# A change to a kernel

A Trainium2 kernel in raw Bass. Each change is traced through the code before it is run; then its result is given, and at the end why.

## The inputs

From the reference program:

~~~python
kernel_name = 'mk_prb_d1_jaxref_r4_38bd3c'
_drawn_inputs = setup_inputs
def setup_inputs(seed: int=0):
    np.random.seed(seed)
    _w = jnp.asarray
    def _L0_attn_setup():
        import jax, jax.numpy as jnp
        import numpy as np
        K_FACTOR = 0.5
        key = jax.random.key(seed)
        k1, k2, k3, k4 = jax.random.split(key, 4)
        B, S, H, I = (1, 512, 1024, 2752)
        x = jax.random.normal(k1, (B, S, H), dtype=jnp.float32)
        w_gate = jax.random.normal(k2, (I, H), dtype=jnp.float32) * 0.02
        w_up = jax.random.normal(k3, (I, H), dtype=jnp.float32) * 0.02
        w_down = jax.random.normal(k4, (H, I), dtype=jnp.float32) * 0.02
        return {'x': x, 'w_gate': w_gate, 'w_up': w_up, 'w_down': w_down}
    _L0_attn_in = _L0_attn_setup()
    def _L0_ffn_setup():
        import jax, jax.numpy as jnp
        import numpy as np
        HID, INT, LAT, NE, K = (1024, 2048, 512, 8, 2)
        LN_EPS = 1e-05
        def _layernorm(x, gamma, beta):
            mu = jnp.mean(x, axis=-1, keepdims=True)
            var = jnp.var(x, axis=-1, keepdims=True)
            return (x - mu) * jax.lax.rsqrt(var + LN_EPS) * gamma + beta
        key = jax.random.key(seed)
        ks = jax.random.split(key, 8)
        s = lambda d: 1.0 / np.sqrt(d)
        return {'hidden_states': jax.random.normal(ks[0], (4, 512, HID), jnp.float32), 'gate_w': jax.random.normal(ks[1], (HID, NE), jnp.float32) * s(HID), 'up_w': jax.random.normal(ks[2], (HID, INT), jnp.float32) * s(HID), 'down_w': jax.random.normal(ks[3], (INT, HID), jnp.float32) * s(INT), 'fc1_w': jax.random.normal(ks[4], (HID, LAT), jnp.float32) * s(HID), 'fc2_w': jax.random.normal(ks[5], (LAT, HID), jnp.float32) * s(LAT), 'expert_w': jax.random.normal(ks[6], (LAT, LAT), jnp.float32), 'ln_gamma': jnp.ones((HID,), jnp.float32), 'ln_beta': jnp.zeros((HID,), jnp.float32)}
    _L0_ffn_in = _L0_ffn_setup()
    _d = {'L0_attn_x': _L0_attn_in['x'], 'L0_attn_w_gate': _L0_attn_in['w_gate'], 'L0_attn_w_up': _L0_attn_in['w_up'], 'L0_attn_w_down': _L0_attn_in['w_down'], 'L0_ffn_gate_w': _L0_ffn_in['gate_w'], 'L0_ffn_up_w': _L0_ffn_in['up_w'], 'L0_ffn_down_w': _L0_ffn_in['down_w'], 'L0_ffn_fc1_w': _L0_ffn_in['fc1_w'], 'L0_ffn_fc2_w': _L0_ffn_in['fc2_w'], 'L0_ffn_expert_w': _L0_ffn_in['expert_w'], 'L0_ffn_ln_gamma': _L0_ffn_in['ln_gamma'], 'L0_ffn_ln_beta': _L0_ffn_in['ln_beta']}
    _x0 = _d['L0_attn_x']
    _d['L0_attn_x'] = jax.random.normal(jax.random.fold_in(jax.random.key(seed), 1), (4, 512, 1024), dtype=_x0.dtype)
    del _x0
    return _d
def setup_inputs(seed=0):
    import zlib
    import numpy as np
    out = dict(_drawn_inputs(seed))
    spreads = {'L0_ffn_ln_gamma': (1.0, 0.2), 'L0_ffn_ln_beta': (0.0, 0.1)}
    factors = {}
    for name, (base, spread) in spreads.items():
        noise = np.random.default_rng([zlib.crc32(name.encode()), seed]).standard_normal(out[name].shape)
        drawn = base * np.exp(spread * noise) if base else spread * noise
        out[name] = jnp.asarray(drawn.astype(out[name].dtype))
    for name, factor in factors.items():
        out[name] = (out[name] * factor).astype(out[name].dtype)
    return out
~~~

## The kernel

This version passes the check below. Parts that the changes do not touch are left out, as marked.

~~~python
from collections import namedtuple
from contextlib import ExitStack
import numpy as np
import concourse.bass as bass
from concourse import mybir
F32 = mybir.dt.float32
F32R = mybir.dt.float32r
I32 = mybir.dt.int32
U8 = mybir.dt.uint8
BF16 = mybir.dt.bfloat16
I16 = mybir.dt.int16
ALU = mybir.AluOpType
ACT = mybir.ActivationFunctionType
AX = mybir.AxisListType
P = 128
N = 512
TOKENS, HID = 2048, 1024
GATED, SHARED, LATENT, EXPERTS = 2752, 2048, 512, 8
KEPT = GATED - GATED // 2
EPS = 1e-5
TILES = N // P
BLOCKS = TOKENS // N
HK = HID // P
HALF = HK // 2
LK = LATENT // P
GK = -(-GATED // P)
LAST = GATED - (GK - 1) * P
PAD = P - LAST
assert PAD == LAST
GC = -(-GATED // N)
TAIL = GATED - (GC - 1) * N
SC = SHARED // N
RING = 6
EXTRA = 4
RAW = 4
LAG = 4
BITS = 31
COUNTS = 6
NEAR = 3
# ... lines 40 to 52 stand in the diff
_tail = (("gate", GC - 1), HK)
_middle = [(("latent", 0), HK), (("hidden", 0), HK), (("hidden", 1), HK),
           (("routed", 0), LK), (("routed", 1), LK), (("shared", 0), HK), (("shared", 1), HK),
# ... lines 56 to 61 stand in the diff
def _first_pair(p):
    found = []
    for n in range(4 * HALF):
# ... lines 65 to 73 stand in the diff
                source = ("mixed", p, k, int(right[1]) - 1)
            else:
                source = (PAIRS[p][int(right[2]) - 1], k + HALF * (int(right[1]) - 1))
            found.append(Granule(("fast", p), HALF * q + k, ("fast", p, q), range(2), k == 0, k == HALF - 1, source))
    return found
def _plain(name, n):
    return [Granule(name, k, name, range(TILES), k == 0, k == n - 1, (name, k)) for k in range(n)]
class Plan:
    def __init__(self, b):
        later = b > 0
        found = _plain(*_tail) if later else []
        for p in range(FAST[b] if later else FIRST_PAIRS):
            found += _fast_pair(p) if later else _first_pair(p)
# ... lines 87 to 99 stand in the diff
        for m, g in enumerate(found):
            self.start.setdefault(g.key, m)
            if g.closes:
# ... lines 103 to 111 stand in the diff
        self.read_up_at = {end[key] + (2 if key[1] in (0, GROUPS[-1]) else LAG): key for key in end if key[0] == "up"}
        if later:
# ... lines 114 to 119 left out
            self.signs_at = {end["fast", p, q] + FAST_LAG + 3: (p, q) for p in range(UP_PAIR) for q in (5, 6)}
# ... lines 121 to 146 stand in the diff
        else:
# ... lines 148 to 150 left out
            self.turned_at.update({out0 + c: [c] for c in range(AHEAD, GK)})
# ... lines 152 to 157 stand in the diff
        self.turn_tokens_at = {out1 + TURN_AFTER[t] + LAG: t for t in range(TILES)}
# ... lines 159 to 163 left out
TURN_LEAD = 5
FIRST_SEARCH = 76
# ... lines 166 to 171 stand in the diff
AT = {bm: g for g, bm in enumerate(STREAM)}
FIRST = [("token", 0), ("token", 1), ("weights", 0), ("token", 2), ("token", 3), ("weights", 1)]
FIRST_AT, _m = {}, 0
# ... lines 175 to 179 left out
def bank_of(b, key):
    if key[0] == "fast":
        _, p, q, j = key
# ... lines 183 to 189 stand in the diff
    return 4 * PLANS[b].sets[key[:2]] + key[2]
def tokens_after(b, m):
    k = m - PLANS[b].out1
    return TURN_AFTER.index(k) if k in TURN_AFTER and b + 1 < BLOCKS else None
FILLED, USE, USED = {}, {}, []
_uses, _used = list(FIRST_USES), 0
for _b, _m in STREAM:
# ... lines 197 to 207 left out
def filled(b, key):
    return FILLED[b, key]
def emptied(b, key):
    bank, use = USE[b, key]
    return bank, 1 + use + 1
def granule_read(eng, granule_used, bank_filled, g):
    b, m = STREAM[g]
    granule = PLANS[b].granules[m]
# ... lines 216 to 219 left out
HIGH_FROM = {"latent": 0, "hidden": LK, "turn": LK + SC * TILES, "token": LK + SC * TILES + GK}
# ... lines 221 to 229 stand in the diff
NS = TILES - NV
# ... lines 231 to 233 left out
assert NEAR == 3
# ... lines 235 to 253 stand in the diff
        _next = (_s + 1) % RING
    SLOT.append(_s)
    BEFORE.append(_last.get(_s))
    _last[_s] = _g
# ... lines 258 to 262 left out
_stores, _last, _raws = [0] * RING, {}, [0] * (2 * RAW)
for _m, _g in enumerate(FIRST_PLAN.granules):
    _stores[SLOT[_m]] += _g.source in LOADED_AGAIN
    STORES.append(_stores[SLOT[_m]])
    _s = _m % (2 * RAW) if _g.step[0] == "pair" else _m % RAW
    RAW_SLOT.append(_s)
    RAW_BEFORE.append(_last.get(_s))
    _last[_s] = _m
# ... lines 271 to 279 left out
OWN_LOADS = {at + i: (n, i) for n, at in OWN_FROM.items() for i in range(4)}
# ... lines 281 to 289 stand in the diff
    _g = PLANS[_b].granules[_m]
# ... lines 291 to 301 left out
# ... lines 302 to 307 stand in the diff
MAG_STEPS = (GC - 1) + 4
SETTLES = 9
def searched(k):
    return 3 if k < 0 else 3 + NV + 2 + k * (NV + SETTLES)
PICKED = searched(COUNTS - 1) + NV + 3
SEARCHES = PICKED + 2 * TILES + 9
def program(nc, x, w_gate, w_up, w_down, up_w, down_w, fc1_w, expert_w, fc2_w, gamma, beta, routed_w, y):
    ctx = ExitStack()
    with ctx:
        def sb(name, shape, dt):
            return ctx.enter_context(nc.sbuf_tensor(name, shape, dt))
        def over(name, shape, dt, offset):
            return nc.alloc_sbuf_tensor_at(name, shape, dt, offset=offset)
        def sem(name):
            return ctx.enter_context(nc.semaphore(name))
        split_w = nc.dram_tensor("split_w", (FIRST_PLAN.count, P, 2, N), F32, kind="Internal").ap()
        mixed_w = nc.dram_tensor("mixed_w", (len(PAIRS) * HALF, 4, P, N), F32, kind="Internal").ap()
# ... lines 325 to 328 left out
        u_at = a_at + size
        rows_at = u_at + size
# ... lines 331 to 333 left out
        acc = over("acc", [P, TILES, HID], F32, acc_at)
# ... lines 335 to 338 left out
        hidden = [over(f"hidden{i}", [P, HK, N], F32R, u_at + i * HK * N * 4) for i in range(2)]
# ... lines 340 to 342 left out
        latent = [first_latent] + [later_latent] * (BLOCKS - 1)
# ... lines 344 to 360 left out
        a11 = [over(f"a11_{j}", [P, HALF, P], F32, signs_at + 4 * j * N) for j in range(2)]
# ... lines 362 to 367 stand in the diff
# ... lines 368 to 406 left out
        banks = [ctx.enter_context(nc.psum_tensor(f"bank{i}", [P, N], F32)) for i in range(8)]
# ... lines 408 to 417 left out
        spilled = [sem(f"spilled{i}") for i in range(4)]
# ... lines 419 to 426 left out
# ... lines 427 to 432 stand in the diff
# ... lines 433 to 435 left out
        bank_filled = sem("bank_filled")
        bank_emptied = [sem(f"bank_emptied{i}") for i in range(8)]
        operand_hi = sem("operand_hi")
# ... lines 439 to 443 left out
        search = sem("search")
        counted = sem("counted")
# ... lines 446 to 453 left out
        masked = sem("masked")
# ... lines 455 to 461 left out
        def words_of(source):
            (kind, i), k = source
            if kind in ("gate", "up"):
                width = N if i < GC - 1 else TAIL + EXPERTS + TAIL
                src = w_gate if kind == "gate" else w_up
                return src[k * P:(k + 1) * P, i * N:i * N + width], width
            if kind == "latent":
                return fc1_w[k * P:(k + 1) * P, :], N
            if kind == "hidden":
                return up_w[k * P:(k + 1) * P, i * N:(i + 1) * N], N
            if kind == "routed":
                return routed_w[k * P:(k + 1) * P, i * N:(i + 1) * N], N
            if kind == "shared":
                k += HK * (i // 2)
                return down_w[k * P:(k + 1) * P, i % 2 * N:(i % 2 + 1) * N], N
            k = CHUNKS[k]
            return w_down[k * P:(k + 1) * P, i * N:(i + 1) * N], N
# ... lines 479 to 503 left out
        def _(sp):
# ... lines 505 to 529 left out
            def load_own_mix(n, i):
# ... lines 531 to 533 left out
                src, width = words_of((PAIRS[p][i // 2], k + i % 2 * HALF))
                sp.dma_start(own[:, i, :], src).then_inc(own_loaded, 16)
# ... lines 536 to 541 stand in the diff
                sp.dma_start(gamma_all[:, :], gamma.to_broadcast([P, HID])).then_inc(consts_loaded, 16)
                sp.dma_start(beta_all[:, :], beta.to_broadcast([P, HID])).then_inc(consts_loaded, 16)
# ... lines 544 to 546 left out
            def load_back(b, c):
                sp.wait_ge(spilled[c], 16 * b)
                sp.dma_start(prod[:, 4 * c:4 * c + 4, :, :], spilled_u[c]).then_inc(up_back[c], 16)
            def load_slot(g):
# ... lines 551 to 563 stand in the diff
                        sp.wait_ge(late_stored, 64 * (n - FIRST_MIXES + 1))
                    sp.dma_start(slot_of(g)[:, 1, :].bitcast(F32), mixed_w[n, MIX_PLACE[i]]).then_inc(slot_loaded[SLOT[g]], 16)
# ... lines 566 to 592 left out
            def other_loads(b, m):
# ... lines 594 to 599 left out
                if b == 0 and m in OWN_LOADS:
# ... lines 601 to 618 stand in the diff
                    if m == plan.out1 + LAG + 2 + t:
# ... lines 620 to 655 left out
        def _(pool):
# ... lines 657 to 670 left out
            def sum_lo(b, i, j):
                columns = slice(j * P, (j + 1) * P)
                pool.wait_ge(summed, 8 * (b - 1) + 4 * j + 4)
                pool.wait_ge(sums_hi, sum_count(b, i, j))
# ... lines 675 to 680 stand in the diff
                pool.wait_ge(late_loaded, 64 * (n - FIRST_MIXES + 1))
                pool.tensor_tensor(b11, b12, b11, ALU.subtract).then_inc(late_mixes, 1)
                pool.tensor_tensor(b12, b22, b12, ALU.subtract).then_inc(late_mixes, 1)
# ... lines 684 to 687 left out
            for b in range(BLOCKS):
                plan = PLANS[b]
                for m in range(plan.count):
# ... lines 691 to 704 left out
                    if b and POOL_LO[g] > POOL_LO[g - 1]:
                        pool.wait_ge(mixed_hi, MIXED[g])
                        pool.tensor_tensor(slot_of(g)[:, 1, :], slot_of(g)[:, 1, :].bitcast(F32), slot_of(g)[:, 0, :],
                                           ALU.subtract).then_inc(pool_lo, 1)
# ... lines 709 to 714 stand in the diff
                        n = i % 2 * TILES + t
                        pool.tensor_tensor(squares[:, n, :], squares[:, n, :], squares[:, n, :],
                                           ALU.mult).then_inc(squared, 1)
# ... lines 718 to 736 left out
        def _(act):
            def split(m):
                width = width_of(FIRST_PLAN.granules[m])
                raw_here(act, m)
                slot_free(act, m)
                act.activation(slot_of(m)[:, 0, 0:width], raw_of(m)[:, 0:width], ACT.Copy).then_inc(hi_ready, 1)
# ... lines 743 to 745 left out
            def count(b, k, n, t):
                act.wait_ge(search, b * SEARCHES + searched(k))
                if b or k >= 0 or n:
                    act.wait_ge(counted, (b * (COUNTS + 1) + k + 1) * NS + n)
                if k < 0:
                    act.activation(junk_s[:, :, :], mag[:, :, t, :], ACT.Copy,
                                   accum_out=cnt[:, t:t + 1]).then_inc(counted, 1)
                else:
                    act.activation(junk_s[:, :, :], mag[:, :, t, :], ACT.Sign, scale=-1.0,
                                   bias=tried[:, 0, t:t + 1], accum_out=cnt[:, t:t + 1]).then_inc(counted, 1)
# ... lines 756 to 774 left out
            def read_fast(b, p, q):
                c, d = (name[1] for name in PAIRS[p])
                for j in range(2):
                    key = ("fast", p, q, j)
                    bank, value = emptied(b, key)
                    if q == 0:
                        act.wait_ge(bank_filled, filled(b, key))
                        act.activation(results_of(PAIRS[p][0])[:, :, j, :],
                                       banks[bank][:, :].rearrange("p (k n) -> p k n", n=P),
                                       ACT.Copy).then_inc(bank_emptied[bank], 1)
                    if q in (2, 4, 5, 6) and PAIRS[p][q in (4, 5)][0] == "gate":
                        chunk, t = {2: (c, j), 4: (d, j), 5: (d, 2 + j), 6: (c, 2 + j)}[q]
# ... lines 787 to 792 stand in the diff
# ... lines 793 to 855 left out
            for b in range(BLOCKS):
                plan = PLANS[b]
                for m in range(plan.count):
# ... lines 859 to 861 left out
                    if plan.granules[m].source[0] == "mixed":
                        act.wait_ge(slot_loaded[SLOT[g]], 16 * LOADS[g])
                        act.activation(slot_of(g)[:, 0, :], slot_of(g)[:, 1, :].bitcast(F32),
                                       ACT.Copy).then_inc(mixed_hi, 1)
# ... lines 866 to 873 stand in the diff
# ... lines 874 to 895 left out
        def _(pe):
# ... lines 897 to 927 left out
            def fast_granule(b, m):
# ... lines 929 to 944 stand in the diff
                        parts = [part[:, row, t * P:(t + 1) * P] for part in tok]
                    last = product(banks[bank_of(b, (*granule.key, j))][:, :], parts, right,
# ... lines 947 to 1031 left out
        def _(dve):
# ... lines 1033 to 1090 left out
            def mix_own(n):
# ... lines 1092 to 1095 left out
                dve.tensor_tensor(b12, b22, b12, ALU.subtract).then_inc(own_mixes, 1)
                dve.wait_ge(own_mixes, at + 1)
# ... lines 1098 to 1103 stand in the diff
                    key = ("fast", p, q, j)
                    bank, value = emptied(b, key)
                    words = banks[bank][:, :].rearrange("p (k n) -> p k n", n=P)
# ... lines 1107 to 1150 left out
            def read_step(b, name):
# ... lines 1152 to 1166 left out
                for t in range(TILES):
# ... lines 1168 to 1170 left out
                    if kind == "latent":
# ... lines 1172 to 1178 stand in the diff
                        dve.scalar_tensor_tensor(out=acc[:, t, cols], in0=banks[bank][:, :], scalar=route[:, t:t + 1],
# ... lines 1180 to 1392 left out
            for b in range(BLOCKS):
                plan = PLANS[b]
                for m in range(plan.count):
# ... lines 1396 to 1400 left out
                    if VECTOR_LOS[g] > (VECTOR_LOS[g - 1] if g else 0):
# ... lines 1402 to 1408 stand in the diff
# ... lines 1409 to 1439 left out
# ... lines 1440 to 1446 stand in the diff
                            inverse(TILES + 8 * b + t, t)
# ... lines 1448 to 1485 left out
~~~

## The check

Each version is built for the chip and then run in the instruction-level simulator with its race detector on. The run must end, and the outputs must be finite and agree with the reference within bounds. A version can fail by a data race, a semaphore race, a deadlock, NaN or inf, wrong values, a read of memory that it has not written, or a refusal by the build. The simulator fills memory that was never written with NaN and refuses most reads of bytes that still belong to an earlier tile.

## Change 1, to the kernel above

~~~diff
--- before.py
+++ after.py
@@ -40,13 +40,20 @@
 AIM = KEPT - 1 - NEAR
 ROUND = 1.5 * 2 ** 23
 PAIRS = [(("gate", 0), ("gate", 1)), (("gate", 2), ("gate", 3)), (("gate", GC - 2), ("up", GC - 2)),
-         (("up", 0), ("up", 1)), (("up", 2), ("up", 3))]
+         (("up", 0), ("up", 1)), (("up", 2), ("up", 3)),
+         (("shared", 0), ("shared", 1)), (("shared", 2), ("shared", 3))]
 FAST = [0, 5, 5, 5]
+WIDE = [False, False, True, True]
+SHARED_PAIRS = [5, 6]
 FIRST_PAIRS = 2
 UP_PAIR, SPILLED = 2, (3, 4)
 PRODUCTS = ["A11 B11", "S2 T2", "A12 B21", "S1 T1", "S4 B22", "S3 T3", "A22 T4"]
+SHARED_PRODUCTS = ["A11 B11", "S3 T3", "A12 B21", "A22 T4", "S1 T1", "S2 T2", "S4 B22"]
+SHARED_TARGETS = {"A11 B11": (11, 12, 21, 22), "S3 T3": (21, 22), "A12 B21": (11,), "A22 T4": (21,),
+                  "S1 T1": (12, 22), "S2 T2": (12, 21, 22), "S4 B22": (12,)}
 PRODUCT_BANK = [[4, 6, 0, 2, 4, 6, 0], [2, 4, 6, 4, 6, 0, 2], [4, 6, 0, 4, 6, 0, 2],
-                [4, 6, 0, 4, 6, 0, 2], [4, 6, 0, 4, 6, 0, 2]]
+                [4, 6, 0, 4, 6, 0, 2], [4, 6, 0, 4, 6, 0, 2],
+                [0, 2, 6, 4, 0, 2, 6], [0, 2, 6, 4, 0, 2, 6]]
 FAST_LAG = 6
 VECTOR_LO = "A22 T4"
 Granule = namedtuple("Granule", "step k key tiles opens closes source")
@@ -56,6 +63,7 @@
            (("hidden", 2), HK), (("hidden", 3), HK)]
 _last = [(("shared", 2), HK), (("shared", 3), HK), *((("up", c), HK) for c in range(GC - 2)), (("out", 0), GK),
          (("out", 1), GK)]
+_WIDE_STEPS = [*_middle[:2], *_middle[3:5], _middle[2], SHARED_PAIRS[0], *_middle[7:9], SHARED_PAIRS[1], *_last[-2:]]
 _later = [*_middle[1:3], _middle[0], *_middle[5:], *_last[:2], *_middle[3:5], *_last[-2:]]
 GROUPS = [GC - 2, GC - 1, *range(GC - 2)]
 CHUNKS = [c for g in GROUPS for c in range(4 * g, min(4 * g + 4, GK))]
@@ -65,9 +73,11 @@
         name, k = PAIRS[p][n % 4 // 2], n // 4 + n % 2 * HALF
         found.append(Granule(("pair", p), n, name, range(TILES), k == 0, n // 4 == HALF - 1 and n % 2 == 1, (name, k)))
     return found
+def products(p):
+    return SHARED_PRODUCTS if p in SHARED_PAIRS else PRODUCTS
 def _fast_pair(p):
     found = []
-    for q, product in enumerate(PRODUCTS):
+    for q, product in enumerate(products(p)):
         right = product.split()[1]
         for k in range(HALF):
             if right[0] == "T":
@@ -87,13 +97,21 @@
         steps = _later
         if not later:
             steps = [_tail, (("gate", GC - 2), HK), *_middle, (("up", GC - 2), HK), *_last]
+        wide = self.wide = WIDE[b]
         for step in steps:
             found += _plain(*step)
-        if later:
+        if wide:
+            found = found[:-sum(n for _, n in steps)]
+            for step in _WIDE_STEPS:
+                found += _fast_pair(step) if step in SHARED_PAIRS else _plain(*step)
+            steps = [step for step in _WIDE_STEPS if step not in SHARED_PAIRS]
+        elif later:
             at = [m for m, g in enumerate(found) if g.step in (("shared", 2), ("shared", 3))]
             found[at[0]:at[-1] + 1] = [found[m] for m in sorted(at, key=lambda m: (found[m].k // HALF, m))]
         self.sets = {_tail[0]: 0, **{("gate", c): c % 2 for c in range(2 * FIRST_PAIRS)}}
         self.sets.update({name: s % 2 for s, (name, n) in enumerate(steps, 1 if later else 0)})
+        if wide:
+            assert [self.sets[name] for name, n in steps] == [1, 0, 1, 0, 1, 0, 1, 0, 1]
         self.granules = found
         self.count = len(found)
         self.start, self.end = {}, {}
@@ -103,9 +121,12 @@
                 self.end[g.key] = m
         self.out0, self.out1 = (self.start[key] for key in (("out", 0), ("out", 1)))
         end, out0, out1 = self.end, self.out0, self.out1
-        ups = end[("shared", 3)] + 1
+        self.units_at, self.early_sum_at, self.units_hi_at, self.early_hi_at = {}, {}, {}, {}
+        self.late_hi_at, self.units_lo_at, self.units_cut_at = {}, {}, {}
+        shared_end = end["fast", SHARED_PAIRS[1], 6] if wide else end[("shared", 3)]
+        ups = shared_end + 1
         self.read_at = {end[key] + LAG: key for key in end if key[0] in ("gate", "latent", "routed", "shared")}
-        if later:
+        if later and not wide:
             for i in range(2):
                 del self.read_at[end["routed", i] + LAG]
                 self.read_at[end["routed", i] + 2] = ("routed", i)
@@ -121,26 +142,57 @@
             self.signs_at[end["fast", UP_PAIR, 6] + FAST_LAG + 3] = (UP_PAIR, 6)
             first, second = (end["fast", p, 6] for p in SPILLED)
             self.up_signs_at = {first + FAST_LAG + 2: 0, first + FAST_LAG + 4: 1, second + 4: 2, second + 5: 3}
+            if wide:
+                for p in SHARED_PAIRS:
+                    done = end["fast", p, 6]
+                    self.fast_at.update({end["fast", p, q] + FAST_LAG: (p, q) for q in range(5)})
+                    self.fast_at.update({done: (p, 5), done + 1: (p, 6)})
+                for n, p in enumerate(SHARED_PAIRS):
+                    even, odd = (end[("hidden", 2 * n + i)] for i in range(2))
+                    begun = self.start[("hidden", 2 * n + 1)]
+                    self.units_cut_at.update({even + 2: (n, 0), odd + 8: (n, 1)})
+                    self.units_at.update({even + 2: (n, 0), odd + 1: (n, 1)})
+                    self.early_sum_at[begun + 2] = n
+                    self.units_hi_at.update({begun + 3: (n, 0), odd + 8: (n, 1)})
+                    self.early_hi_at[begun + 4] = n
+                    self.late_hi_at[odd + 9] = n
+                    self.units_lo_at.update({begun + 5: (n, "early"), odd + 8: (n, "A12"), odd + 10: (n, "A22"),
+                                             odd + 12: (n, "S1"), odd + 15: (n, "S2"), odd + 19: (n, "S4")})
+            self.norm_load = shared_end + 1 if wide else last + 12
             self.spill_at = {first + FAST_LAG + 3: 0, first + FAST_LAG + 5: 1, second + 6: 2, second + 7: 3}
         first = last + 7 if later else FIRST_SEARCH
         steps_at = [first + (4 if later else 8) * k for k in range(COUNTS + 2)]
+        if wide:
+            steps_at = [last + 6 + 7 * k // 2 for k in range(COUNTS + 2)]
+            first = steps_at[0]
         self.mean_at = self.search_from = first
         self.search_at = {m: k for k, m in enumerate(steps_at[1:COUNTS + 1])}
-        self.search_end = steps_at[COUNTS + 1] + 3 * TILES + 1
-        self.pick_at = {steps_at[COUNTS + 1] + 3 * t: t for t in range(TILES)}
-        self.pick_from = steps_at[COUNTS + 1]
+        self.pick_from = self.start[("hidden", 2)] + 1 if wide else steps_at[COUNTS + 1]
+        self.search_end = self.pick_from + (2 if wide else 3) * TILES + 1
+        self.pick_at = {self.pick_from + (2 if wide else 3) * t: t for t in range(TILES)}
         self.count_at = {first: -1, **self.search_at}
         order = [GC - 1, 1, 0, 3, 2, 4] if later else [0, 1, 2, 3, GC - 1, 4]
         self.signs_before = {c: i + (i > order.index(GC - 1)) for i, c in enumerate(order)}
-        self.back_at = end[("shared", 3)] if later else None
-        read = {("up", c): self.back_at + 4 + 3 * c for c in range(4)} if later else {}
+        self.back_at = {}
+        if wide:
+            self.back_at = {end["fast", SHARED_PAIRS[1], 3]: [0], shared_end: [1], out0 + 1: [2], out0 + 3: [3]}
+            read = {("up", c): out0 + at - 1 for c, at in enumerate((-1, 3, 6, 9))}
+        elif later:
+            self.back_at = {shared_end: range(4)}
+            read = {("up", c): shared_end + 4 + 3 * c for c in range(4)}
+        else:
+            read = {}
         read.update({key: end[key] + LAG for key in end})
         self.mask_at = {max(self.search_end + 1 + i, read.get(("up", g), 0) + 1): g
                         for i, g in enumerate(GROUPS[:-1])}
-        self.mask_at[out0 + 5 if later else out0 + 3] = GROUPS[-1]
+        self.mask_at[out0 + 9 if wide else out0 + 5 if later else out0 + 3] = GROUPS[-1]
         self.gated_at = {out0 - TURN_LEAD + c: c for c in range(GK)}
+        if wide:
+            for c in range(6):
+                del self.gated_at[out0 - TURN_LEAD + c]
+            self.gated_at.update({self.search_end + 3 + c: c for c in range(6)})
         if later:
-            self.turns_after = {out0 + at: turns for at, turns in LATER_TURNS.items()}
+            self.turns_after = {out0 + at: turns for at, turns in (WIDE_TURNS if wide else LATER_TURNS).items()}
             self.turned_at = {m + 2: turns for m, turns in self.turns_after.items()}
             self.turns_after.update({out0 + i - 4: [i] for i in range(LATER_AHEAD, GK)})
             self.turned_at.update({out0 + i: [i] for i in range(LATER_AHEAD, GK)})
@@ -152,6 +204,8 @@
         assert len(self.mask_at) == GC
         self.read_hidden_at = {end[("hidden", i)] + LAG: ("hidden", i) for i in range(SC)}
         self.hidden_at = {end[("hidden", i)] + LAG + 1 + (1 if later and i > 1 else 2) * t: (i, t) for i in range(SC) for t in range(TILES)}
+        if wide:
+            self.read_hidden_at, self.hidden_at = {}, {}
         self.norm_at = [out0 + 6 + (3 if later else 5) * t for t in range(TILES)]
         self.tokens_at = [out0 + 20, out0 + 21] if later else [out1 + 2, out1 + 4]
         self.tokens_at += [out1 + 10, out1 + 14]
@@ -166,6 +220,8 @@
 LATER_TURNS = {-3: [0], -2: [1], 0: [2, 3], 1: [4, 5]}
 LATER_AHEAD = 6
 LATER_TURN_BANK = [0, 3, 4, 5, 6, 7]
+WIDE_TURNS = {-6: [0], -4: [1], -1: [2], 0: [3], 1: [4, 5]}
+WIDE_TURN_BANK = [4, 5, 4, 5, 6, 7]
 PLANS = [Plan(b) for b in range(BLOCKS)]
 FIRST_PLAN = PLANS[0]
 STREAM = [(b, m) for b in range(BLOCKS) for m in range(PLANS[b].count)]
@@ -183,7 +239,7 @@
         return PRODUCT_BANK[p][q] + j
     if key[0] == "turn":
         if b:
-            return LATER_TURN_BANK[key[1]] if key[1] < LATER_AHEAD else 4 + (key[1] - 2) % 4
+            return (WIDE_TURN_BANK if WIDE[b] else LATER_TURN_BANK)[key[1]] if key[1] < LATER_AHEAD else 4 + (key[1] - 2) % 4
         return key[1] if key[1] < AHEAD else 4 + key[1] % 4
     if key[0] == "token":
         return 2 * (key[1] % 2) + key[2]
@@ -221,9 +277,9 @@
 LATENT_AFTER = 2 * TILES
 HIGHS = LK + SC * TILES + GK + 2 * TILES
 def highs(b, kind, n):
-    if b and kind == "latent":
+    if b and not WIDE[b] and kind == "latent":
         n += LATENT_AFTER
-    if b and kind == "hidden" and n <= LATENT_AFTER:
+    if b and not WIDE[b] and kind == "hidden" and n <= LATENT_AFTER:
         n -= LK
     return 2 * TILES + b * HIGHS + HIGH_FROM[kind] + n
 NV = TILES // 2
@@ -235,19 +291,21 @@
 SQUARE_LAG = 2
 COUNT_LAG = 1
 _scalar = [("gate", c) for c in range(GC)] + [("latent", 0)] + [("hidden", i) for i in range(SC)]
-SCALAR_READS = [_scalar + [(kind, i) for i in range(2)] for kind in ["routed"] + ["shared"] * (BLOCKS - 1)]
+SCALAR_READS = [_scalar + [(kind, i) for i in range(2)] for kind in ("shared" if b and not wide else "routed" for b, wide in enumerate(WIDE))]
 GPSIMD_HI = []
 def scalar_his(m):
     return sum(1 for x in range(m + 1) if x not in GPSIMD_HI)
-SLOT, BEFORE, LOADS = [], [], []
+SLOT, BEFORE, LOADS, PHASE = [], [], [], {}
 _last, _loads, _next = {}, [0] * (RING + EXTRA), 0
 for _g, (_b, _m) in enumerate(STREAM):
     _fast = PLANS[_b].granules[_m].step[0] == "fast"
-    if _fast and PLANS[_b].start["fast", 0, 0] == _m:
+    _phase = [_p for _p in (0, *SHARED_PAIRS) if PLANS[_b].start.get(("fast", _p, 0)) == _m]
+    if _phase:
+        _from, PHASE[_b, _phase[0]] = _m, _m
         _order = [(_next + i) % RING for i in range(RING)] + list(range(RING, RING + EXTRA))
         _last.update({_s: _g - 1 for _s in range(RING, RING + EXTRA)})
     if _fast:
-        _s = _order[(_m - PLANS[_b].start["fast", 0, 0]) % (RING + EXTRA)]
+        _s = _order[(_m - _from) % (RING + EXTRA)]
     else:
         _s = _next
     if _s < RING:
@@ -281,9 +339,15 @@
 OWN_AT = {at + 5: n for n, at in OWN_FROM.items()}
 OWN_STORES = {at + 6: n for n, at in OWN_FROM.items()}
 FIRST_NORM_LOAD = 158
+SHARED_SETS = range(SHARED_PAIRS[0] * HALF, (SHARED_PAIRS[1] + 1) * HALF)
+SHARED_FROM = {n: 158 + 7 * i for i, n in enumerate(SHARED_SETS)}
+SHARED_LOADS = {at + i: (n, i) for n, at in SHARED_FROM.items() for i in range(4)}
+SHARED_AT = {at + 5: n for n, at in SHARED_FROM.items()}
+SHARED_STORES = {at + 6: n for n, at in SHARED_FROM.items()}
 MIX_PLACE = [0, 3, 2, 1]
 def vector_makes(granule):
-    return PRODUCTS[granule.key[2]] == VECTOR_LO and granule.key[1] < SPILLED[0]
+    _, p, q = granule.key
+    return products(p)[q] == VECTOR_LO and (p < SPILLED[0] or p in SHARED_PAIRS)
 MIXED, POOL_LO, VECTOR_LOS = [], [], []
 _pool, _vector = 0, 0
 for _b, _m in STREAM:
@@ -302,6 +366,16 @@
 def sum_count(b, i, j):
     return len(SUM_ORDER) * (b - 1) + SUM_ORDER.index((i, j)) + 1
 FAST_SILUS = 4 * (GC - 1)
+UNIT_SLOT = {"A11": (0, 1), "A12": (2, 3), "A22": (4, 5), "S1": (6, 7)}
+SUM_SLOT = {"S3": (0, 1), "S2": (3, 2), "S4": (4, 5)}
+EARLY_RAW = 2
+UNIT_SUMS = 1 + 2 * HALF + 1
+UNIT_HIS = 4
+UNIT_LOS = ["A11", "S3", *(("A12", k) for k in range(HALF)), "A22", "S1", "S2", "S4"]
+def shared_round(b, n):
+    return 2 * WIDE[:b].count(True) + n
+def unit_lo(b, n, what):
+    return len(UNIT_LOS) * shared_round(b, n) + UNIT_LOS.index(what) + 1
 SIGNED = [(b, g) for b in range(1, BLOCKS) for g in (GC - 2, 0, 1, 2, 3)]
 def pair_of(g):
     return next((p, side) for p, pair in enumerate(PAIRS) for side, name in enumerate(pair) if name == ("up", g))
@@ -362,6 +436,16 @@
         a12 = [over(f"a12_{j}", [P, HALF, P], F32, signs_at + 8 * N + 4 * j * N) for j in range(2)]
         a22 = over("a22", [P, HALF, P], F32, signs_at + 16 * N)
         assert 20 * N <= GK * TILES * P
+        unit_raw = over("unit_raw", [P, 8, HALF, 2 * P], F32, u_at)
+        unit_r = over("unit_r", [P, 8, HALF, 2 * P], F32R, u_at)
+        unit_sums = over("unit_sums", [P, 6, HALF, 2 * P], F32, rows_at)
+        unit_sums_r = over("unit_sums_r", [P, 6, HALF, 2 * P], F32R, rows_at)
+        assert 6 * HALF * 2 * P * 4 <= 2 * HID * 4 + RAW * N * 4 + GK * TILES * P
+        shared_own = over("shared_own", [P, 4, N], F32, rows_at)
+        def unit_parts(name):
+            if name in SUM_SLOT:
+                return [unit_sums_r[:, i, :, :] for i in SUM_SLOT[name]]
+            return [unit_r[:, i, :, :] for i in UNIT_SLOT[name]]
         ident = sb("ident", [P, P], F32)
         gamma_all = sb("gamma_all", [P, HID], F32)
         more_at = nc.sbuf_base - HID * 4
@@ -427,6 +511,14 @@
         sums_lo = sem("sums_lo")
         fast_silu = sem("fast_silu")
         up_signed = sem("up_signed")
+        units_cut = sem("units_cut")
+        units_made = sem("units_made")
+        unit_summed = sem("unit_summed")
+        unit_sum_hi = sem("unit_sum_hi")
+        units_lo = sem("units_lo")
+        shared_loaded = sem("shared_loaded")
+        shared_mixes = sem("shared_mixes")
+        shared_stored = sem("shared_stored")
         rows_loaded = [sem(f"rows_loaded{i}") for i in range(2)]
         consts_loaded = sem("consts_loaded")
         ident_ready = sem("ident_ready")
@@ -536,6 +628,17 @@
             def store_own_mix(n):
                 sp.wait_ge(own_mixes, 4 * (n - OWN_SETS[0]) + 4)
                 sp.dma_start(mixed_w[n].rearrange("i p n -> p i n"), own[:, :, :]).then_inc(own_stored, 16)
+            def load_shared_mix(n, i):
+                p, k = n // HALF, n % HALF
+                if n > SHARED_SETS[0]:
+                    sp.wait_ge(shared_stored, 16 * (n - SHARED_SETS[0]))
+                else:
+                    sp.wait_ge(bank_filled, filled(1, ("fast", FAST[1] - 1, len(PRODUCTS) - 1, 1)))
+                src, width = words_of((PAIRS[p][i // 2], k + i % 2 * HALF))
+                sp.dma_start(shared_own[:, i, :], src).then_inc(shared_loaded, 16)
+            def store_shared_mix(n):
+                sp.wait_ge(shared_mixes, 4 * (n - SHARED_SETS[0]) + 4)
+                sp.dma_start(mixed_w[n].rearrange("i p n -> p i n"), shared_own[:, :, :]).then_inc(shared_stored, 16)
             def load_norm(b):
                 if b == 0:
                     sp.wait_ge(own_stored, 16 * len(OWN_SETS))
@@ -551,13 +654,22 @@
                 b, m = STREAM[g]
                 granule = PLANS[b].granules[m]
                 slot_free(sp, g)
-                if SLOT[g] >= RING and m < PLANS[b].start["fast", 0, 0] + RING + EXTRA:
+                if SLOT[g] >= RING and m < PHASE[b, 0] + RING + EXTRA:
                     sp.wait_ge(apply_step, b * 4 * TILES)
+                for n, p in enumerate(SHARED_PAIRS):
+                    if WIDE[b] and SLOT[g] >= RING and m in range(PHASE[b, p], PHASE[b, p] + RING + EXTRA):
+                        if n == 0:
+                            sp.wait_ge(search, b * SEARCHES + searched(COUNTS - 1) + NV)
+                            sp.wait_ge(counted, (b + 1) * (COUNTS + 1) * NS)
+                        else:
+                            sp.wait_ge(masked, (b * GC + 1) * TILES)
                 if granule.source[0] == "mixed":
                     _, p, k, i = granule.source
                     n = p * HALF + k
                     if n < FIRST_MIXES:
                         sp.wait_ge(mixes_stored[n % 2], 16 * (n // 2 + 1))
+                    elif n in SHARED_SETS:
+                        sp.wait_ge(shared_stored, 16 * (n - SHARED_SETS[0] + 1))
                     elif n in OWN_SETS:
                         sp.wait_ge(own_stored, 16 * (n - OWN_SETS[0] + 1))
                     else:
@@ -601,18 +713,24 @@
                     load_own_mix(*OWN_LOADS[m])
                 if b == 0 and m in OWN_STORES:
                     store_own_mix(OWN_STORES[m])
-                if m == (plan.fast_end + 12 if b else FIRST_NORM_LOAD):
+                if b == 1 and m in SHARED_LOADS:
+                    load_shared_mix(*SHARED_LOADS[m])
+                if b == 1 and m in SHARED_STORES:
+                    store_shared_mix(SHARED_STORES[m])
+                if m == (plan.norm_load if b else FIRST_NORM_LOAD):
                     load_norm(b)
                 if b:
                     if m in plan.spill_at:
                         spill(b, plan.spill_at[m])
-                    if m == plan.back_at:
-                        for c in range(4):
-                            load_back(b, c)
+                    for c in plan.back_at.get(m, []):
+                        load_back(b, c)
                 for t in range(TILES):
                     if m == plan.residual_load[t]:
                         if t < 2:
-                            sp.wait_ge(bank_filled, filled(b, ("shared", 3, TILES - 1) if b else ("routed", 1, TILES - 1)))
+                            final = ("fast", SHARED_PAIRS[1], 6, 1) if WIDE[b] else ("shared", 3, TILES - 1)
+                            sp.wait_ge(bank_filled, filled(b, final if b else ("routed", 1, TILES - 1)))
+                            if b == 1:
+                                sp.wait_ge(shared_stored, 16 * len(SHARED_SETS))
                         else:
                             sp.wait_ge(apply_step, b * 4 * TILES + 4 * (t - 1))
                         load_rows(b, t)
@@ -675,6 +793,39 @@
                 whole = sums_raw[i][:, :, columns] if i < 3 else {3: a11, 4: a12}[i][j][:, :, :]
                 pool.tensor_tensor(sums[i][1][:, :, columns], whole, sums[i][0][:, :, columns],
                                    ALU.subtract).then_inc(sums_lo, 1)
+            def lower_units(b, n, what):
+                at = shared_round(b, n)
+                if what == "early":
+                    hi, lo = UNIT_SLOT["A11"]
+                    pool.wait_ge(unit_summed, at * UNIT_SUMS + 1)
+                    pool.wait_ge(operand_hi, highs(b, "hidden", (2 * n + 1) * TILES))
+                    pool.tensor_tensor(unit_r[:, lo, :, :], unit_raw[:, lo, :, :], unit_r[:, hi, :, :],
+                                       ALU.subtract).then_inc(units_lo, 1)
+                    hi, lo = SUM_SLOT["S3"]
+                    pool.wait_ge(unit_sum_hi, at * UNIT_HIS + 1)
+                    pool.tensor_tensor(unit_sums_r[:, lo, :, :], unit_sums[:, EARLY_RAW, :, :], unit_sums_r[:, hi, :, :],
+                                       ALU.subtract).then_inc(units_lo, 1)
+                elif what == "A12":
+                    hi, lo = UNIT_SLOT[what]
+                    for k in range(HALF):
+                        pool.wait_ge(unit_summed, at * UNIT_SUMS + 1 + 2 * k + 2)
+                        pool.wait_ge(operand_hi, highs(b, "hidden", (2 * n + 1) * TILES + k + 1))
+                        pool.tensor_tensor(unit_r[:, lo, k, :], unit_raw[:, lo, k, :], unit_r[:, hi, k, :],
+                                           ALU.subtract).then_inc(units_lo, 1)
+                elif what in UNIT_SLOT:
+                    hi, lo = UNIT_SLOT[what]
+                    pool.wait_ge(unit_summed, (at + 1) * UNIT_SUMS)
+                    if what == "S1":
+                        pool.wait_ge(unit_sum_hi, at * UNIT_HIS + 4)
+                    else:
+                        pool.wait_ge(operand_hi, highs(b, "hidden", (2 * n + 2) * TILES))
+                    pool.tensor_tensor(unit_r[:, lo, :, :], unit_raw[:, lo, :, :], unit_r[:, hi, :, :],
+                                       ALU.subtract).then_inc(units_lo, 1)
+                else:
+                    hi, lo = SUM_SLOT[what]
+                    pool.wait_ge(unit_sum_hi, at * UNIT_HIS + {"S2": 2, "S4": 3}[what])
+                    pool.tensor_tensor(unit_sums_r[:, lo, :, :], unit_sums[:, lo, :, :], unit_sums_r[:, hi, :, :],
+                                       ALU.subtract).then_inc(units_lo, 1)
             def late_mix(n):
                 b11, b21, b12, b22 = (late_place(n, i) for i in range(4))
                 at = 4 * (n - FIRST_MIXES)
@@ -709,6 +860,8 @@
                     if m in SUMS_LO_AT[b]:
                         for j in range(2):
                             sum_lo(b, SUMS_LO_AT[b][m], j)
+                    if m in plan.units_lo_at:
+                        lower_units(b, *plan.units_lo_at[m])
                     if m - SQUARE_LAG in plan.hidden_at:
                         i, t = plan.hidden_at[m - SQUARE_LAG]
                         pool.wait_ge(operand_hi, highs(b, "hidden", i * TILES + t + 1))
@@ -787,6 +940,34 @@
                         words = mag[:, 4 * chunk:4 * chunk + 4, t, :]
                         act.wait_ge(bank_emptied[bank], value)
                         act.activation(words, words, ACT.Silu).then_inc(fast_silu, 1)
+            def cut_units(b, n, odd):
+                if n == 0 and not odd:
+                    for c in range(4):
+                        act.wait_ge(spilled[c], 16 * b)
+                for k in range(HALF):
+                    words = banks[bank_of(b, ("hidden", 2 * n + odd, k))][:, :].rearrange("p (h n) -> p h n", h=2)
+                    act.wait_ge(bank_filled, filled(b, ("hidden", 2 * n + odd, k)))
+                    act.activation(unit_raw[:, 3:6:2, k, :] if odd else unit_raw[:, 1:8:6, k, :], words,
+                                   ACT.Relu).then_inc(units_cut, 1)
+            def upper_units(b, n, odd):
+                for k in range(HALF):
+                    act.wait_ge(units_made, shared_round(b, n) * 2 * HALF + odd * HALF + k + 1)
+                    hi, words = ((unit_r[:, 2:5:2, k, :], unit_raw[:, 3:6:2, k, :]) if odd else
+                                 (unit_r[:, 0, k, :], unit_raw[:, 1, k, :]))
+                    act.activation(hi, words, ACT.Copy).then_inc(operand_hi, 1)
+            def upper_early_sum(b, n):
+                act.wait_ge(unit_summed, shared_round(b, n) * UNIT_SUMS + 1)
+                act.activation(unit_sums_r[:, SUM_SLOT["S3"][0], :, :], unit_sums[:, EARLY_RAW, :, :],
+                               ACT.Copy).then_inc(unit_sum_hi, 1)
+            def upper_late_sums(b, n):
+                at = shared_round(b, n) * UNIT_SUMS
+                act.wait_ge(unit_summed, at + UNIT_SUMS - 1)
+                for name in ("S2", "S4"):
+                    hi, lo = SUM_SLOT[name]
+                    act.activation(unit_sums_r[:, hi, :, :], unit_sums[:, lo, :, :], ACT.Copy).then_inc(unit_sum_hi, 1)
+                hi, lo = UNIT_SLOT["S1"]
+                act.wait_ge(unit_summed, at + UNIT_SUMS)
+                act.activation(unit_r[:, hi, :, :], unit_raw[:, lo, :, :], ACT.Copy).then_inc(unit_sum_hi, 1)
             def read_step(b, name):
                 kind, i = name
                 if kind == "latent" and b == 0:
@@ -866,8 +1047,16 @@
                     if m in SUMS_HI_AT[b]:
                         for j in range(2):
                             sum_hi(b, SUMS_HI_AT[b][m], j)
-                    if b and m in plan.fast_at:
+                    if b and m in plan.fast_at and plan.fast_at[m][0] not in SHARED_PAIRS:
                         read_fast(b, *plan.fast_at[m])
+                    if m in plan.units_cut_at:
+                        cut_units(b, *plan.units_cut_at[m])
+                    if m in plan.units_hi_at:
+                        upper_units(b, *plan.units_hi_at[m])
+                    if m in plan.early_hi_at:
+                        upper_early_sum(b, plan.early_hi_at[m])
+                    if m in plan.late_hi_at:
+                        upper_late_sums(b, plan.late_hi_at[m])
                     for at in (plan.read_at, plan.read_hidden_at):
                         if m in at and at[m] in SCALAR_READS[b]:
                             read_step(b, at[m])
@@ -929,16 +1118,22 @@
                 granule = PLANS[b].granules[m]
                 _, p, q = granule.key
                 k = granule.k % HALF
-                left = PRODUCTS[q].split()[0]
+                left = products(p)[q].split()[0]
                 weights_here(b, m)
-                if granule.opens and left[0] == "S":
+                if p in SHARED_PAIRS:
+                    n = SHARED_PAIRS.index(p)
+                    if granule.opens or left == "A12":
+                        pe.wait_ge(units_lo, unit_lo(b, n, (left, k) if left == "A12" else left))
+                elif granule.opens and left[0] == "S":
                     pe.wait_ge(sums_lo, sum_count(b, int(left[1]), 1))
                 right = [slot_of(AT[b, m])[:, part, :] for part in range(2)]
                 for j in range(2):
                     if granule.opens:
                         wait_bank(b, (*granule.key, j))
                     columns = slice(j * P, (j + 1) * P)
-                    if left[0] == "S":
+                    if p in SHARED_PAIRS:
+                        parts = [part[:, k, columns] for part in unit_parts(left)]
+                    elif left[0] == "S":
                         parts = [part[:, k, columns] for part in sums[int(left[1])]]
                     else:
                         t, row = j + 2 * (int(left[1]) - 1), k + HALF * (int(left[2]) - 1)
@@ -1098,6 +1293,56 @@
                 dve.tensor_tensor(b22, b22, b11, ALU.subtract).then_inc(own_mixes, 1)
                 dve.wait_ge(own_mixes, at + 3)
                 dve.tensor_tensor(b21, b21, b22, ALU.subtract).then_inc(own_mixes, 1)
+            def mix_shared(n):
+                b11, b21, b12, b22 = (shared_own[:, i, :] for i in range(4))
+                at = 4 * (n - SHARED_SETS[0])
+                dve.wait_ge(shared_loaded, 64 * (n - SHARED_SETS[0] + 1))
+                dve.tensor_tensor(b11, b12, b11, ALU.subtract).then_inc(shared_mixes, 1)
+                dve.tensor_tensor(b12, b22, b12, ALU.subtract).then_inc(shared_mixes, 1)
+                dve.wait_ge(shared_mixes, at + 1)
+                dve.tensor_tensor(b22, b22, b11, ALU.subtract).then_inc(shared_mixes, 1)
+                dve.wait_ge(shared_mixes, at + 3)
+                dve.tensor_tensor(b21, b21, b22, ALU.subtract).then_inc(shared_mixes, 1)
+            def make_units(b, n, odd):
+                at = shared_round(b, n)
+                for k in range(HALF):
+                    bank = bank_of(b, ("hidden", 2 * n + odd, k))
+                    words = banks[bank][:, :].rearrange("p (h n) -> p h n", h=2)
+                    out = unit_raw[:, 3:6:2, k, :] if odd else unit_raw[:, 1:8:6, k, :]
+                    dve.wait_ge(units_cut, at * 2 * HALF + odd * HALF + k + 1)
+                    dve.scalar_tensor_tensor(out=out, in0=words, scalar=0.0, in1=out, op0=ALU.max,
+                                             op1=ALU.mult).then_inc(bank_emptied[bank], 1)
+                    value = emptied(b, ("hidden", 2 * n + odd, k))[1]
+                    dve.wait_ge(bank_emptied[bank], value)
+                    dve.sem_inc(units_made, 1)
+                if not odd:
+                    return
+                a12, a22, s3 = unit_raw[:, 3, :, :], unit_raw[:, 5, :, :], unit_sums[:, EARLY_RAW, :, :]
+                s4 = unit_sums[:, SUM_SLOT["S4"][1], :, :]
+                dve.wait_ge(units_lo, unit_lo(b, n, "S3"))
+                for k in range(HALF):
+                    dve.tensor_tensor(s3[:, k, :], a22[:, k, :], s3[:, k, :], ALU.subtract).then_inc(unit_summed, 1)
+                    dve.wait_ge(unit_summed, at * UNIT_SUMS + 1 + 2 * k + 1)
+                    dve.tensor_tensor(s4[:, k, :], a12[:, k, :], s3[:, k, :], ALU.subtract).then_inc(unit_summed, 1)
+                dve.tensor_tensor(unit_raw[:, 7, :, :], unit_raw[:, 7, :, :], a22, ALU.add).then_inc(unit_summed, 1)
+            def early_sum(b, n):
+                if n == 0:
+                    dve.wait_ge(bank_filled, filled(b, ("routed", 1, TILES - 1)))
+                dve.tensor_tensor(unit_sums[:, EARLY_RAW, :, :], unit_raw[:, 1, :, :], unit_raw[:, 7, :, :],
+                                  ALU.subtract).then_inc(unit_summed, 1)
+            def read_shared(b, p, q):
+                for j in range(2):
+                    bank, value = emptied(b, ("fast", p, q, j))
+                    dve.wait_ge(bank_filled, filled(b, ("fast", p, q, j)))
+                    targets = SHARED_TARGETS[SHARED_PRODUCTS[q]]
+                    for target in targets:
+                        t, i = j + 2 * (target // 20), target % 10 - 1
+                        if p == SHARED_PAIRS[0] and q == 0:
+                            other, other_value = emptied(b, ("routed", i, t))
+                            dve.wait_ge(bank_emptied[other], other_value)
+                        words = acc[:, t, i * N:(i + 1) * N]
+                        ins = dve.tensor_tensor(words, banks[bank][:, :], words, ALU.add)
+                    ins.then_inc(bank_emptied[bank], 1)
             def read_fast(b, p, q):
                 left, right = (results_of(name) for name in PAIRS[p])
                 for j in range(2):
@@ -1172,7 +1417,7 @@
                         dve.wait_ge(operand_hi, highs(b, kind, t + 1))
                         dve.tensor_tensor(latent[b][1][:, t, :], banks[bank][:, :], latent[b][0][:, t, :],
                                           ALU.subtract).then_inc(bank_emptied[bank], 1)
-                    if kind == "routed" and b:
+                    if kind == "routed" and b and not WIDE[b]:
                         dve.wait_ge(bank_filled, filled(b, key))
                         over_bank, over_value = emptied(b, ("shared", 2 + i, t))
                         dve.wait_ge(bank_emptied[over_bank], over_value)
@@ -1402,7 +1647,15 @@
                         dve.wait_ge(mixed_hi, MIXED[g])
                         dve.tensor_tensor(slot_of(g)[:, 1, :], slot_of(g)[:, 1, :].bitcast(F32), slot_of(g)[:, 0, :],
                                           ALU.subtract).then_inc(vector_lo, 1)
-                    if b and m in plan.fast_at and plan.fast_at[m][1]:
+                    if b == 1 and m in SHARED_AT:
+                        mix_shared(SHARED_AT[m])
+                    if m in plan.units_at:
+                        make_units(b, *plan.units_at[m])
+                    if m in plan.early_sum_at:
+                        early_sum(b, plan.early_sum_at[m])
+                    if b and m in plan.fast_at and plan.fast_at[m][0] in SHARED_PAIRS:
+                        read_shared(b, *plan.fast_at[m])
+                    elif b and m in plan.fast_at and plan.fast_at[m][1]:
                         read_fast(b, *plan.fast_at[m])
                     if b and m in plan.signs_at:
                         p, q = plan.signs_at[m]
@@ -1440,7 +1693,8 @@
                     for t in range(TILES):
                         if m == plan.norm_at[t]:
                             for i in range(2):
-                                bank, value = emptied(b, ("routed", i, t) if b else ("shared", 2 + i, t))
+                                key = ("fast", SHARED_PAIRS[1], 5 + i, t % 2) if WIDE[b] else ("routed", i, t)
+                                bank, value = emptied(b, key if b else ("shared", 2 + i, t))
                                 dve.wait_ge(bank_emptied[bank], value)
                             moments(TILES + 8 * b + t, t, acc[:, t, :])
                         if m == plan.norm_at[t] + 1:
~~~

### Trace

1. Hunks, in order.
 - Constants: two shared pairs, `WIDE`, `SHARED_PRODUCTS`, `SHARED_TARGETS`, two `PRODUCT_BANK` rows, `_WIDE_STEPS`.
 - `Plan`: wide order, unit schedules, `back_at`, masks, gating, turns.
 - `bank_of`, `highs`, `SCALAR_READS`, slot phases, `SHARED_*` load tables, `unit_lo` counts.
 - Buffers: `unit_raw`/`unit_r` at `u_at`; `unit_sums` and `shared_own` at `rows_at`. Eight semaphores.
 - SP: shared mix loads and stores, extra-slot waits, staged `load_back`, residual waits. Pool: `lower_units`.
 - Scalar: `cut_units`, `upper_units` and two sum uppers. PE: left operands from units.
 - Vector: `mix_shared`, `make_units`, `early_sum`, `read_shared`, norm waits.

2. Is the algebra right? `mix_shared` leaves T1=B12-B11 at place 0, T3=B22-B12 at 2, T2=B22-T1 at 3 and T4=B21-T2 at 1. `MIX_PLACE = [0, 3, 2, 1]` selects these. The Winograd form gives C11=P1+A12B21, C12=P1+S2T2+S1T1+S4B22, C21=P1+S2T2+S3T3+A22T4 and C22=P1+S2T2+S3T3+S1T1. `SHARED_TARGETS` lists exactly that. Target 21 gives `t = j + 2`, i = 0. Closed.

3. Units. The even half is cut into slots 1 and 7 (A11, A21), the odd half into 3 and 5 (A12, A22). `early_sum` makes S3=A11-A21 in sum slot 2; later slot 2 becomes A22-S3=S2, slot 5 A12-S2=S4, and unit slot 7 A21+A22=S1. Is raw S3 overwritten too early? `dve.wait_ge(units_lo, unit_lo(b, n, "S3"))` comes after pool has read raw S3, and pool waited for its upper part. Counts per round: `unit_summed` 1+8+1=10, `unit_sum_hi` 4, `units_lo` 10. For b=3, n=1 the round is 3, so bases are 30, 12 and 30. A12 lowering at k=0 waits base+3, past both S2[0] and S4[0]. These agree.

4. `operand_hi`: four even and four odd increments per pair, 16 per block, equal to SC*TILES. Latent precedes hidden in `_WIDE_STEPS`, so dropping the `LATENT_AFTER` shift for wide blocks fits.

5. Overlays. `unit_raw` is 8*4*256*4 = 32768 bytes, the size of the two hidden buffers. `cut_units` waits `spilled[c]` at 16*b before its first write. `unit_sums` is 24576 bytes against 8192+8192+11264 = 27648. The first sum write waits for the last routed fill. `shared_own` takes 8192 bytes and begins after block 1's last fast fill; residual loads wait for all 8 stores. The later life of the signs is mostly in left-out lines.

6. Can `load_back` overwrite a unit that PE still reads? Its only printed wait is `spilled`. Chunk 0 goes at fast start+15, A11 ends at start+3. Chunk 1 goes at start+27, A12 ends at start+11. Chunk 2 goes at out0+1, A22 ends at out0-13. Chunk 3 goes at out0+3, S1 ends at out0-9. Each gap is at least 12 granules, beyond the 10 slots whose `slot_free` SP has passed if it loads at m or ahead. The SP loop is left out; nothing printed contradicts it.

7. Deadlock? Vector enters odd `make_units` at odd+1 and scalar cuts at odd+8. The search's counting steps end near last+28, before odd+1 = last+33, so scalar needs nothing later from vector. PE runs A11B11 and S3T3 meanwhile, on banks 0-3. Phase-6 extra slots wait for the first mask, at hidden-2 start+11, before vector's block at +16. No cycle appears.

8. Banks: q4 reuses 0/1 at start+16 after the q0 read at start+9; q5 reuses 2/3 at start+20 after +13; q6 reuses 6/7 at start+24 after +17. Turns use 4 and 5 at out0-6 and out0-4, after the q3 read at out0-7. PE waits on the bank counts. Masks number six, matching GC.

9. `read_shared` on vector: `words = acc[:, t, i * N:(i + 1) * N]`, then `ins = dve.tensor_tensor(words, banks[bank][:, :], words, ALU.add)`, with only `ins.then_inc(bank_emptied[bank], 1)` at the end. Each product reads `acc` words that an earlier product wrote on this engine. Which wait stands between?
 q0 at start+9 writes all eight blocks. q1 at start+13 reads blocks 21 and 22. Its waits: `bank_filled` for q1, on banks 2/3. PE waits for banks 0/1 to be emptied only at q4, so that fill says nothing of q0's adds. The routed wait is for q == 0 only. `value` is fetched and never waited on.

10. Could another vector wait cover it by chaining? Vector's lower parts, for granules start+12 to start+15, wait `mixed_hi`; that rests on slot loads, hence on PE finishing granules ten earlier (start+2 to start+5), which do not depend on banks 0/1 being emptied. Nothing printed between start+9 and start+13 waits on vector's own increment. q5's read of q4's block 12 and q6's of q5's block 12 are alike, since bank reuse reaches back four products only.

11. Does engine order close it? The Trainium skill's Vector page warns that the pipeline drain does not make a same-engine read-after-write safe without a semaphore; it also says one intervening Vector op removed staleness when measured. Between q0's j=0 add to acc[2] and q1's read of it there are several ops, so hardware values would likely be right. The check has a race detector, however. In the passing code, `mix_own` follows its b11 write with another op and still waits `own_mixes, at + 1`; the old routed read waits on the bank of `("shared", 2 + i, t)`, outside `SCALAR_READS` and so presumably vector's own; `moments` waits likewise. The new `make_units` and S2/S4 chain also wait. Only `read_shared` omits it.

12. Weighing: algebra, counts, overlays and banks hold on printed lines. The open access is the accumulation into `acc` across products, unordered by any semaphore on every schedule. The forecast is a data race first reported at q1's add after q0's. The remaining doubt is whether the detector takes vector's queue order, with ops between, as ordering enough.

Verdict before the run: it fails with a data race (chance of passing: 40 in 100).

### Result

The version failed with a data race.

~~~text
RaceCondition: Single-core race (core 0)
READ(acc_49) without proper synchronization with prior op WRITE(acc_49) which is DVE instruction #1017, but this READ is only synchronized with DVE instructions through #1014.
Prior Instruction I-22199 : DVE TensorTensor wait:S[bank_emptied6]>=53 out=[dt.float32@acc_49_set+2048:[[4096, 128], [1, 512]]] in=[dt.float32@bank0_set:[[512, 128], [1, 512]], dt.float32@acc_49_set+2048:[[4096, 128], [1, 512]]] op=AluOpType.add 
Current Instruction I-22216 : DVE TensorTensor wait:S[bank_filled]>=395 out=[dt.float32@acc_49_set+2048:[[4096, 128], [1, 512]]] in=[dt.float32@bank2_set:[[512, 128], [1, 512]], dt.float32@acc_49_set+2048:[[4096, 128], [1, 512]]] op=AluOpType.add 
~~~

## Trying a fix

Step 9 found it: the prior write is q0's `bank0` add, behind the routed wait `bank_emptied6` >= 53; the current read is q1's `bank2` add, behind `bank_filled` >= 395. Both use `acc_49_set+2048`. Every later product, and the second pair's q0, needs the preceding product's emptied count.

~~~diff
--- before.py
+++ after.py
@@ -1335,4 +1335,8 @@
                     bank, value = emptied(b, ("fast", p, q, j))
                     dve.wait_ge(bank_filled, filled(b, ("fast", p, q, j)))
+                    if q or p != SHARED_PAIRS[0]:
+                        before = (p, q - 1) if q else (SHARED_PAIRS[0], len(SHARED_PRODUCTS) - 1)
+                        done_bank, done_value = emptied(b, ("fast", *before, j))
+                        dve.wait_ge(bank_emptied[done_bank], done_value)
                     targets = SHARED_TARGETS[SHARED_PRODUCTS[q]]
                     for target in targets:
~~~

Each j touches only tiles j and j + 2. The preceding product's last add for that j carries the increment, so its count orders all earlier adds to those tiles. The increment is already issued by vector, so no cycle arises, and later increments on that bank follow the counted one through PE's bank wait. The remaining doubt is a second fault hidden later in the wide blocks, in turns, masks or overlays whose lines are partly left out. Chance of passing: 70 in 100.

The patched version passed the check.

The run confirms that the waits remove the reported race and that no other fault shows in the simulator; the patched version was not run on a chip. It cures the fault and keeps the whole change. "Every later product ... needs" is too strong: q2 and q4 are covered by earlier waits, q3 by its own `bank_filled` wait, since PE fills it only after vector's lower parts for start+14 and start+15, and the second pair's q0 by `make_units` between the pairs. Those waits were not tested alone.

## Why change 1 failed

By the message's own terms, this read is only synchronized with DVE instructions through #1014: without a wait or an explicit drain, the detector does not order a same-engine read-after-write on VectorE. Before the change, the vector's routed read waited on the `("shared", 2 + i, t)` bank first.

On a chip the values would probably survive. At least five adds lie between the named pair, and that page measured one intervening Vector op removing the staleness. A chip was not run.

The trace in hindsight. The forecast was right, and for the reported cause: step 9 decided it, and step 10 rightly found no chained wait for the reported pair. The doubt in step 12 is settled: the detector does not take queue order, even with at least five adds between, as ordering.

One sentence of step 9 takes in too much. Not "each product" reads what an earlier product wrote: the first shared pair's q0 reads the routed results, and it has its own wait for them.

Step 6 rests on the left-out SP loop and layout of `prod`, step 7 on the left-out definition of `last`, and step 11 presumes whose read empties the `("shared", 2 + i, t)` bank. The patched version's pass is consistent with steps 2 to 8, in the simulator only.

To carry over. When a change accumulates several PSUM products into the same SBUF words on VectorE, look for a wait that covers the completion of the previous add to those words, either on that add or on something ordered after it. A wait that the new PSUM bank is filled supplies it only where that fill was itself ordered after the previous add.
